# A change to a kernel

A Trainium2 kernel in Tile for eight cores. Each change is traced through the code before it is run; then its result is given, and at the end why.

## The inputs

From the reference program:

~~~python
kernel_name = 'mk_macaron_d1_jaxref_r4_af0282'
~~~

The reference program's inputs, by name, type and shape, before any split over the cores:

~~~text
L0_attn_X: bfloat16 [4, 512, 512]
L0_attn_ln_w: bfloat16 [512]
L0_attn_ln_b: bfloat16 [512]
L0_attn_W_in: bfloat16 [512, 1536]
L0_attn_W_out: bfloat16 [512, 512]
L0_ffn_gate_w: bfloat16 [512, 64]
L0_ffn_bias: bfloat16 [64]
L0_ffn_w_gate: bfloat16 [64, 512, 192]
L0_ffn_w_up: bfloat16 [64, 512, 192]
L0_ffn_w_down: bfloat16 [64, 192, 512]
L0_ffn_ws_gate: bfloat16 [512, 192]
L0_ffn_ws_up: bfloat16 [512, 192]
L0_ffn_ws_down: bfloat16 [192, 512]
~~~

## The kernel

This version passes the check below. Lines that stand in the diff are not repeated here, as marked.

~~~python
import numpy as np
import concourse.bass as bass
from concourse import mybir
A = mybir.AluOpType
AF = mybir.ActivationFunctionType
AX = mybir.AxisListType
BF = mybir.dt.bfloat16
F32 = mybir.dt.float32
F16 = mybir.dt.float16
I32 = mybir.dt.int32
U32 = mybir.dt.uint32
ALL = [list(range(8))]
# ... lines 13 to 18 stand in the diff
    }
def _consts():
    p = np.arange(128)
# ... lines 22 to 28 stand in the diff
            for lo in range(8):
                S[hi * 8 + e, lo, lo, hi] = 1
    S = S.reshape(128, 768)
    diag = np.zeros((128, 8))
# ... lines 33 to 42 stand in the diff
    cos = np.repeat(np.cos(ang), 2, axis=1)
    sin = np.stack([-np.sin(ang), np.sin(ang)], axis=-1).reshape(512, 16)
    return np.concatenate([cos, sin], 1).astype(np.float32)
def kernel(tc, ins, outs):
    nc = tc.nc
    X = ins["L0_attn_X"].rearrange("b s d -> (b s) d")
    out = outs[0].rearrange("b s d -> (b s) d")
    pid = nc.partition_id()
    cst_d = nc.inline_tensor(_consts(), name="cst_tab")
    rope_d = nc.inline_tensor(_rope(), name="rope_tab")
    with (
        tc.sbuf_pool(name="w", bufs=1) as wp,
        tc.sbuf_pool(name="act", bufs=1) as ap,
        tc.sbuf_pool(name="work", bufs=2) as wk,
# ... lines 57 to 64 stand in the diff
        ones = cst[:, 256:384]
# ... lines 66 to 72 stand in the diff
        nc.sync.dma_start(out=biasb[:], in_=ins["L0_ffn_bias"][:].unsqueeze(0).broadcast_to([128, 64]))
        wsg = wp.tile([128, 4, 192], BF, name="wsg")
        wsu = wp.tile([128, 4, 192], BF, name="wsu")
        wsd = wp.tile([96, 2, 512], BF, name="wsd")
# ... lines 77 to 110 stand in the diff
        nc.vector.tensor_copy(bias[:, 0], biasb[:])
        lnw = wp.tile([128, 2, 4], F32, name="lnw")
        nc.vector.tensor_copy(lnw[:], lnwb[:])
        x = ap.tile([128, 2, 512], F32, name="x0")
        nc.vector.tensor_copy(x[:], x0b[:])
        def ln_stats(x, tag):
            st = wk.tile([128, 2, 6], F32, name="st" + tag, tag="st")
            mv = ap.tile([128, 2, 2], F32, name="mv" + tag, tag="mv")
            for t in range(2):
                nc.vector.bn_stats(st[:, t], x[:, t])
                nc.vector.bn_aggr(mv[:, t], st[:, t])
            ve = ap.tile([128, 2], F32, name="ve" + tag, tag="ve")
            rs = ap.tile([128, 2], F32, name="rs" + tag, tag="rs")
            nc.vector.tensor_scalar(ve[:], mv[:, :, 1], 1e-5, None, op0=A.add)
            nc.gpsimd.tensor_tensor(rs[:], in0=ve[:], in1=mhalf[:, 0:2], op=A.pow)
            return mv, rs
        def ffn(x, tag):
            with tc.sbuf_pool(name="ffn" + tag, bufs=1) as fp:
                return ffn_(x, tag, fp)
        def ffn_(x, tag, fp):
            mv, rs = ln_stats(x, tag)
            xn = wk.tile([128, 2, 512], F32, name="xn" + tag, tag="xn", bufs=1)
            xh = ap.tile([128, 2, 512], F16, name="xh" + tag, tag="xh")
            xl = wk.tile([128, 2, 512], F16, name="xl" + tag, tag="xl", bufs=1)
            for t in range(2):
                nc.vector.tensor_scalar(xn[:, t], x[:, t], mv[:, t, 0:1], rs[:, t:t + 1], op0=A.subtract, op1=A.mult)
                nc.scalar.copy(xh[:, t], xn[:, t])
                nc.vector.tensor_tensor(xl[:, t], in0=xn[:, t], in1=xh[:, t], op=A.subtract)
            xg = dp.tile([2048, 512], F16, name="xg" + tag)
# ... lines 140 to 147 stand in the diff
                for src, dst in ((xh, xT), (xl, xTl)):
                    for t in range(2):
                        pt = ps.tile([128, 4, 128], F16, name="pt", tag="pt")
                        for c in range(4):
                            nc.tensor.transpose(pt[:, c], src[:, t, c::4], ident)
                        eng = nc.vector if src is xh else nc.scalar
                        if src is xh:
                            nc.vector.tensor_copy(dst[:, :, t * 128:(t + 1) * 128], pt[:])
                        else:
                            nc.scalar.copy(dst[:, :, t * 128:(t + 1) * 128], pt[:])
                lg = ps.tile([128, 2, 64], F32, name="lg", tag="lg", bufs=1)
                for t in range(2):
                    n = 0
                    for src in (xT, xTl):
                        for c in range(4):
                            nc.tensor.matmul(lg[:, t], lhsT=src[:, c, t * 128:(t + 1) * 128], rhs=gw[:, c], start=(n == 0), stop=(n == 7))
                            n += 1
                th = wk.tile([128, 2, 64], F32, name="th", tag="th")
                nc.scalar.activation(th[:], lg[:], AF.Tanh, scale=0.5)
                hs = ap.tile([96, 2, 256], F16, name="hs" + tag, tag="hs")
                sgs = wk.tile([96, 2, 256], F16, name="sgs", tag="sgs")
                for c2 in range(2):
                    psg = ps.tile([96, 2, 256], F32, name="psg", tag="psg")
                    for gi, w in enumerate((wsg, wsu)):
                        for c in range(4):
                            nc.tensor.matmul(psg[:, gi], lhsT=w[:, c, c2::2], rhs=xT[:, c], start=(c == 0), stop=(c == 3))
                    nc.scalar.activation(sgs[:, c2], psg[:, 0], AF.Silu)
                    nc.vector.scalar_tensor_tensor(hs[:, c2], in0=psg[:, 1], scalar=0.5, in1=sgs[:, c2], op0=A.mult, op1=A.mult)
            s = wk.tile([128, 2, 64], F32, name="s", tag="s")
            nc.vector.tensor_scalar(s[:], th[:], 0.5, 0.5, op0=A.mult, op1=A.add)
            sb = wk.tile([128, 2, 64], F32, name="sb", tag="sb")
            nc.vector.tensor_tensor(sb[:], in0=s[:], in1=bias[:].broadcast_to([128, 2, 64]), op=A.add)
            g8 = wk.tile([128, 16, 8], F32, name="g8", tag="g8")
            for g in range(16):
                nc.vector.max(g8[:, g], sb[:].rearrange("p t (g e) -> p (t g) e", e=8)[:, g])
            gs = wk.tile([128, 2, 8], F32, name="gs", tag="gs")
            nc.vector.tensor_tensor(gs[:].rearrange("p t g -> p (t g)"), in0=g8[:, :, 0], in1=g8[:, :, 1], op=A.add)
            gm8 = wk.tile([128, 2, 8], F32, name="gm8", tag="gm8")
            gm = wk.tile([128, 2, 8], F32, name="gm", tag="gm")
            gneg = wk.tile([128, 2, 8], F32, name="gneg", tag="gneg")
            tmp = wk.tile([128, 2, 64], F32, name="tmp", tag="tmp")
            t8 = wk.tile([128, 2, 8], F32, name="t8", tag="t8")
            wm = wk.tile([128, 2, 64], F32, name="wm", tag="wm")
            ws = wk.tile([128, 2], F32, name="wsum", tag="wsum")
            snd = wk.tile([128, 8, 2, 2, 8], F16, name="snd", tag="snd")
            for t in range(2):
                nc.vector.max(gm8[:, t], gs[:, t])
                nc.vector.tensor_scalar(gm[:, t], gs[:, t], gm8[:, t, 3:4], None, op0=A.is_ge)
                nc.vector.tensor_scalar(gneg[:, t], gm[:, t], 1.0, 1.0e6, op0=A.subtract, op1=A.mult)
                v = lambda a: a[:, t].rearrange("p (g e) -> p g e", e=8)
                b8 = lambda a: a[:, t].unsqueeze(2).broadcast_to([128, 8, 8])
                nc.vector.tensor_tensor(v(tmp), in0=v(sb), in1=b8(gm), op=A.mult)
                nc.vector.tensor_tensor(v(tmp), in0=v(tmp), in1=b8(gneg), op=A.add)
                nc.vector.max(t8[:, t], tmp[:, t])
                nc.vector.tensor_scalar(snd[:, :, t, 1, :], v(tmp), t8[:, t, 5:6], None, op0=A.is_ge)
                nc.vector.scalar_tensor_tensor(wm[:, t], in0=tmp[:, t], scalar=t8[:, t, 5:6], in1=s[:, t], op0=A.is_ge, op1=A.mult, accum_out=ws[:, t:t + 1])
            wr = wk.tile([128, 2], F32, name="wr", tag="wr")
            nc.vector.reciprocal(wr[:], ws[:])
            for t in range(2):
                nc.vector.tensor_scalar(snd[:, :, t, 0, :], wm[:, t].rearrange("p (g e) -> p g e", e=8), wr[:, t:t + 1], 1.25, op0=A.mult, op1=A.mult)
            rcv = ap.tile([128, 8, 2, 2, 8], F16, name="rcv" + tag, tag="rcv")
            with tc.collective(replica_groups=ALL, shared_outs=[rcv[:]], sems=1, stream="rt") as cc:
                (recv,) = cc.sems
                inc = cc.remote_dma_broadcast_einops(
# ... lines 212 to 267 stand in the diff
                    xe = wk.tile([128, 4, 96], F16, name="xe", tag="xe", bufs=3)
                    nc.vector.tensor_copy(xe[:], pt[:])
                    gu = ps.tile([96, 4, 96], F32, name="gu", tag="gu")
# ... lines 271 to 314 stand in the diff
                return attn_(x, tp)
        def attn_(x, tp):
            mv, rs = ln_stats(x, "a")
            r2 = tp.tile([128, 2], F32, name="r2")
            t2 = tp.tile([128, 2], F32, name="t2")
            nc.vector.tensor_tensor(t2[:], in0=rs[:], in1=rs[:], op=A.mult)
            nc.vector.tensor_tensor(t2[:], in0=t2[:], in1=mv[:, :, 1], op=A.mult)
            nc.vector.tensor_scalar(t2[:], t2[:], 1e-5, None, op0=A.add)
            nc.gpsimd.tensor_tensor(r2[:], in0=t2[:], in1=mhalf[:, 0:2], op=A.pow)
            nc.vector.tensor_tensor(r2[:], in0=r2[:], in1=rs[:], op=A.mult)
            z1 = tp.tile([128, 2, 512], F32, name="z1")
            z2 = tp.tile([128, 2, 512], F16, name="z2")
            for t in range(2):
                nc.vector.tensor_scalar(z2[:, t], x[:, t], mv[:, t, 0:1], r2[:, t:t + 1], op0=A.subtract, op1=A.mult)
                nc.vector.tensor_scalar(z1[:, t], x[:, t], mv[:, t, 0:1], rs[:, t:t + 1], op0=A.subtract, op1=A.mult)
            xz = tp.tile([128, 2, 512], F32, name="xz")
            nc.gpsimd.tensor_tensor(xz[:], in0=x[:], in1=z1[:], op=A.add)
            xaT = tp.tile([128, 4, 256], F16, name="xaT")
            with tc.psum_pool(name="psD", bufs=2) as ps:
                for t in range(2):
                    pt = ps.tile([128, 4, 128], F16, name="pt", tag="pt")
                    for c in range(4):
                        nc.tensor.transpose(pt[:, c], z2[:, t, c::4], ident)
                    for c in range(4):
                        if c % 2:
                            nc.vector.tensor_scalar(xaT[:, c, t * 128:(t + 1) * 128], pt[:, c], lnw[:, 0, c:c + 1], lnw[:, 1, c:c + 1], op0=A.mult, op1=A.add)
                        else:
                            nc.scalar.activation(xaT[:, c, t * 128:(t + 1) * 128], pt[:, c], AF.Identity, scale=lnw[:, 0, c:c + 1], bias=lnw[:, 1, c:c + 1])
            ag = dp.tile([8, 128, 1024], F16, name="ag")
            with tc.collective(replica_groups=ALL, shared_outs=[ag[:]], sems=1, stream="ag") as cc:
# ... lines 345 to 350 stand in the diff
            KT = tp.tile([128, 4, 512], F16, name="KT")
            V = tp.tile([128, 4, 16, 33], F16, name="V")
            nc.gpsimd.memset(V[:, :, :, 32:33], 1.0)
            with tc.psum_pool(name="psF", bufs=2) as ps:
                def rope(src, tab, dstT, col):
                    q16 = wk.tile([128, 16, 32], F16, name="q16", tag="q16")
                    sv = src[:].rearrange("p (h d) -> p h d", d=32)
                    ta = wk.tile([128, 16, 16], F32, name="ta", tag="ta")
                    tb = wk.tile([128, 16, 16], F32, name="tb", tag="tb")
                    nc.scalar.copy(q16[:, :, 16:32], sv[:, :, 16:32])
                    nc.vector.tensor_tensor(ta[:], in0=sv[:, :, 0:16], in1=tab[:, 0:16].unsqueeze(1).broadcast_to([128, 16, 16]), op=A.mult)
                    for k in range(2):
                        nc.vector.tensor_tensor(tb[:, :, k::2], in0=sv[:, :, 1 - k:16:2], in1=tab[:, 16 + k:32:2].unsqueeze(1).broadcast_to([128, 16, 8]), op=A.mult)
                    nc.vector.tensor_tensor(q16[:, :, 0:16], in0=ta[:], in1=tb[:], op=A.add)
                    pt = ps.tile([128, 4, 128], F16, name="ptq", tag="ptq")
                    for c in range(4):
                        nc.tensor.transpose(pt[:, c], q16[:, 4 * c:4 * c + 4].rearrange("p h d -> p (h d)"), ident)
                    nc.scalar.copy(dstT[:, :, col:col + 128], pt[:])
                for t in range(2):
                    pq = ps.tile([128, 512], F32, name="pq", tag="pq")
                    for c in range(4):
                        nc.tensor.matmul(pq[:], lhsT=xaT[:, c, t * 128:(t + 1) * 128], rhs=win[:, c, 0:512], start=(c == 0), stop=(c == 3))
                    rope(pq, ropeQ[:, t], QT, t * 128)
                for kt in range(4):
                    lh = [xp[:, kt // 2, c, (kt % 2) * 128:(kt % 2) * 128 + 128] for c in range(4)]
# ... lines 376 to 382 stand in the diff
                    nc.scalar.copy(V[:, kt, :, 0:32], pv[:].rearrange("p (h d) -> p h d", d=32))
            nms = []
            for k in range(2):
                nm = tp.tile([128, 2, 4, 32], F16, name=f"nm{k}")
# ... lines 387 to 424 stand in the diff
                    pt = ps.tile([128, 4, 128], F16, name="ptc", tag="ptc")
                    for c in range(4):
                        nc.tensor.transpose(pt[:, c], ctx[:, t, 4 * c:4 * c + 4].rearrange("p h d -> p (h d)"), ident)
                    cT = wk.tile([128, 4, 128], F16, name="cT", tag="cT")
                    nc.scalar.copy(cT[:], pt[:])
                    po = ps.tile([128, 512], F32, name="poo", tag="poo")
                    for c in range(4):
                        nc.tensor.matmul(po[:], lhsT=cT[:, c], rhs=wout[:, c], start=(c == 0), stop=(c == 3))
                    nc.vector.tensor_tensor(x2[:, t], in0=po[:], in1=xz[:, t], op=A.add)
            return x2
        x1 = ffn(x, "1")
# ... lines 436 to 446 stand in the diff
~~~

## The check

Each version is built for the chip and then run in the instruction-level simulator with its race detector on. The run must end, and the outputs must be finite and agree with the reference within bounds. A version can fail by a data race, a semaphore race, a deadlock, NaN or inf, wrong values, a read of memory that it has not written, or a refusal by the build. The simulator fills memory that was never written with NaN and refuses most reads of bytes that still belong to an earlier tile. Tile gives a tile its slot at its first write; tiles of one tag take their slots in the order in which the code first writes them, while other ready work may be reordered; a deadlock over slots is found when the kernel is built.

## Change 1, to the kernel above

~~~diff
--- before.py
+++ after.py
@@ -13,6 +13,7 @@
 M8 = ("core_a", "core_b", "hbm")
 def input_shard_spec():
     return {
+        "L0_attn_X": (("core_a", "core_b"), "hbm", None),
         "L0_ffn_w_gate": (M8, None, None),
         "L0_ffn_w_up": (M8, None, None),
         "L0_ffn_w_down": (M8, None, None),
@@ -22,7 +23,8 @@
     ident = np.eye(128)
     upper = (p[:, None] < p[None, :]).astype(np.float64)
     ones = np.ones((128, 128))
-    tok = (p[:, None, None] + 128 * np.arange(16)[None, :, None] + np.zeros((1, 1, 8))).reshape(128, 128)
+    i = np.arange(16)
+    tok = (1 + 2 * p[:, None, None] + (256 * (i // 2) + i % 2)[None, :, None] + np.zeros((1, 1, 8))).reshape(128, 128)
     S = np.zeros((128, 8, 8, 12))
     for hi in range(12):
         for e in range(8):
@@ -33,10 +35,7 @@
     for hi in range(12):
         for e in range(8):
             diag[hi * 8 + e, e] = 1
-    sel = np.zeros((128, 4, 128))
-    for j in range(4):
-        sel[j, j, :] = 1
-    return np.concatenate([ident, upper, ones, tok, S, diag, sel.reshape(128, 512)], 1).astype(np.float16)
+    return np.concatenate([ident, upper, ones, tok, S, diag], 1).astype(np.float16)
 def _rope():
     inv = 1.0 / 10000.0 ** (np.arange(0, 16, 2) / 16.0)
     ang = np.arange(512)[:, None] * inv[None, :]
@@ -57,8 +56,8 @@
         tc.tile_pool(name="dram", bufs=1, space=bass.MemoryType.DRAM) as dp,
     ):
         x0b = ap.tile([128, 2, 512], BF, name="x0b")
-        nc.sync.dma_start(out=x0b[:], in_=X[bass.ds(pid * 256, 256), :].rearrange("(t p) d -> p t d", p=128))
-        cst = wp.tile([128, 4 * 128 + 768 + 8 + 512], F16, name="cst")
+        nc.sync.dma_start(out=x0b[:], in_=X.rearrange("(p t) d -> p t d", t=2))
+        cst = wp.tile([128, 4 * 128 + 768 + 8], F16, name="cst")
         nc.scalar.dma_start(out=cst[:], in_=cst_d[:, :])
         ident = cst[:, 0:128]
         upper = cst[:, 128:256]
@@ -66,7 +65,6 @@
         tokc = cst[:, 384:512]
         Ssel = cst[0:96, 512:1280].rearrange("p (l s) -> p l s", l=8)
         diag = cst[0:96, 1280:1288]
-        sel = cst[0:4, 1288:1800].rearrange("p (j k) -> p j k", j=4)
         gw = wp.tile([128, 4, 64], BF, name="gw")
         nc.sync.dma_start(out=gw[:], in_=ins["L0_ffn_gate_w"].rearrange("(p c) e -> p c e", c=4))
         biasb = wp.tile([128, 64], BF, name="biasb")
@@ -77,34 +75,52 @@
         nc.sync.dma_start(out=wsg[:], in_=ins["L0_ffn_ws_gate"].rearrange("(p c) f -> p c f", c=4))
         nc.sync.dma_start(out=wsu[:], in_=ins["L0_ffn_ws_up"].rearrange("(p c) f -> p c f", c=4))
         nc.sync.dma_start(out=wsd[:], in_=ins["L0_ffn_ws_down"].rearrange("(p c) d -> p c d", c=2))
-        wg = wp.tile([128, 8, 4, 192], BF, name="wg")
-        wu = wp.tile([128, 8, 4, 192], BF, name="wu")
-        wd = wp.tile([96, 8, 2, 512], BF, name="wd")
-        wgv = ins["L0_ffn_w_gate"].rearrange("e (p c) f -> p e c f", c=4)
-        wuv = ins["L0_ffn_w_up"].rearrange("e (p c) f -> p e c f", c=4)
-        wdv = ins["L0_ffn_w_down"].rearrange("e (p c) d -> p e c d", c=2)
-        for h in range(2):
-            s = slice(4 * h, 4 * h + 4)
-            nc.sync.dma_start(out=wg[:, s], in_=wgv[:, s])
-            nc.sync.dma_start(out=wu[:, s], in_=wuv[:, s])
-            nc.sync.dma_start(out=wd[:, s], in_=wdv[:, s])
-        win = wp.tile([128, 4, 1536], BF, name="win")
-        nc.sync.dma_start(out=win[:], in_=ins["L0_attn_W_in"].rearrange("(p c) f -> p c f", c=4))
-        wout = wp.tile([128, 4, 512], BF, name="wout")
-        nc.sync.dma_start(out=wout[:], in_=ins["L0_attn_W_out"].rearrange("(c p) d -> p c d", p=128))
         lnwb = wp.tile([128, 2, 4], BF, name="lnwb")
         nc.sync.dma_start(out=lnwb[:, 0], in_=ins["L0_attn_ln_w"].rearrange("(p c) -> p c", c=4))
         nc.sync.dma_start(out=lnwb[:, 1], in_=ins["L0_attn_ln_b"].rearrange("(p c) -> p c", c=4))
-        ropeK = wp.tile([128, 4, 32], F32, name="ropeK")
-        nc.sync.dma_start(out=ropeK[:], in_=rope_d[:, :].rearrange("(k p) f -> p k f", p=128))
+        wg = [wp.tile([128, 4, 192], BF, name=f"wg{e}") for e in range(8)]
+        wu = [wp.tile([128, 4, 192], BF, name=f"wu{e}") for e in range(8)]
+        wd = [wp.tile([96, 2, 512], BF, name=f"wd{e}") for e in range(8)]
+        wgv = ins["L0_ffn_w_gate"].rearrange("e (p c) f -> e p c f", c=4)
+        wuv = ins["L0_ffn_w_up"].rearrange("e (p c) f -> e p c f", c=4)
+        wdv = ins["L0_ffn_w_down"].rearrange("e (p c) d -> e p c d", c=2)
+        zt = wp.tile([128, 512], F16, name="zt")
+        nc.gpsimd.memset(zt[:], 0.0)
+        ybuf = {(f, k): dp.tile([2144, 512], F16, name=f"y{f}{k}") for f in "12" for k in range(2)}
+        def gate(tile, dep):
+            idx = (slice(0, 1),) + tuple(slice(0, 1) for _ in tile.shape[1:])
+            nc.vector.tensor_copy(tile[idx], dep)
+        def load_expert(e, dep=None):
+            if dep is not None:
+                gate(wg[e], dep)
+            nc.sync.dma_start(out=wg[e][:], in_=wgv[e])
+            nc.sync.dma_start(out=wu[e][:], in_=wuv[e])
+            nc.sync.dma_start(out=wd[e][:], in_=wdv[e])
+        def zero(f, k, h, dep=None):
+            y = ybuf[(f, k)]
+            if dep is not None:
+                nc.vector.tensor_scalar(zt[0:1, 0:1], dep, 0.0, None, op0=A.mult)
+            nc.sync.dma_start(out=y[1024 * h:1024 * h + 1024].rearrange("(p q) d -> p q d", q=8), in_=zt[:].unsqueeze(1).broadcast_to([128, 8, 512]))
+            if h:
+                nc.sync.dma_start(out=y[2048:2144], in_=zt[0:96])
+        for e in range(2):
+            load_expert(e)
+        win = wp.tile([128, 4, 1536], BF, name="win")
+        wout = wp.tile([128, 4, 512], BF, name="wout")
+        ropeK = wp.tile([128, 2, 2, 32], F32, name="ropeK")
         ropeQ = wp.tile([128, 2, 32], F32, name="ropeQ")
-        nc.sync.dma_start(out=ropeQ[:], in_=rope_d[bass.ds((pid % 2) * 256, 256), :].rearrange("(k p) f -> p k f", p=128))
+        def load_attn(dep):
+            gate(win, dep)
+            nc.sync.dma_start(out=win[:], in_=ins["L0_attn_W_in"].rearrange("(p c) f -> p c f", c=4))
+            nc.sync.dma_start(out=ropeK[:], in_=rope_d[:, :].rearrange("(k p t) f -> p k t f", p=128, t=2))
+            nc.sync.dma_start(out=ropeQ[:], in_=rope_d[bass.ds((pid % 2) * 256, 256), :].rearrange("(p t) f -> p t f", t=2))
+            nc.sync.dma_start(out=wout[:], in_=ins["L0_attn_W_out"].rearrange("(c p) d -> p c d", p=128))
         iotaHi = wp.tile([128, 1, 12, 8], F16, name="iotaHi")
         nc.gpsimd.iota(iotaHi[:], pattern=[[0, 1], [1, 12], [0, 8]], base=0, channel_multiplier=0, allow_small_or_imprecise_dtypes=True)
         iotaLo = wp.tile([128, 8, 128], F16, name="iotaLo")
         nc.gpsimd.iota(iotaLo[:], pattern=[[1, 8], [0, 128]], base=0, channel_multiplier=0, allow_small_or_imprecise_dtypes=True)
-        iotaT = wp.tile([128, 2048], F16, name="iotaT")
-        nc.gpsimd.iota(iotaT[:], pattern=[[1, 2048]], base=0, channel_multiplier=0, allow_small_or_imprecise_dtypes=True)
+        dumi = wp.tile([96, 1], F32, name="dumi")
+        nc.gpsimd.iota(dumi[:], pattern=[[0, 1]], base=2049, channel_multiplier=1, allow_small_or_imprecise_dtypes=True)
         mhalf = wp.tile([128, 4], F32, name="mhalf")
         nc.vector.memset(mhalf[:], -0.5)
         bias = wp.tile([128, 1, 64], F32, name="bias")
@@ -140,8 +156,10 @@
             with tc.collective(replica_groups=ALL, shared_outs=[xg[:]], sems=1, stream="xg") as cc:
                 (recv,) = cc.sems
                 inc = cc.remote_dma_broadcast_einops(
-                    xg[:].rearrange("(q p) d -> p q d", p=128), xh[:], remote_sem=recv, repeat="R p t d -> S p (R t) d")
+                    xg[:].rearrange("(R p t) d -> R p (t d)", p=128, t=2), xh[:].rearrange("p t d -> p (t d)"), remote_sem=recv, repeat="R p f -> S R p f")
                 cc.wait_inc(recv, inc, acquire=[xg[:]])
+            if tag == "1":
+                load_expert(2, xh[0:1, 1, 0:1])
             xT = ap.tile([128, 4, 256], F16, name="xT" + tag, tag="xT")
             xTl = wk.tile([128, 4, 256], F16, name="xTl" + tag, tag="xTl", bufs=1)
             with tc.psum_pool(name="psA" + tag, bufs=2) as ps:
@@ -212,56 +230,94 @@
                     rcv[:].rearrange("p R t v e -> p R (t v e)"), snd[:].rearrange("p S t v e -> p S (t v e)"),
                     remote_sem=recv, rearrange="R p S f -> S p R f")
                 cc.wait_inc(recv, inc, acquire=[rcv[:]])
+            if tag == "1":
+                zero("1", 0, 0, snd[0:1, 0, 1, 0, 0:1])
+                zero("1", 0, 1)
+                load_expert(3)
+                load_expert(4)
             Mi = rcv[:].rearrange("p R t v e -> p (R t) v e")[:, :, 1]
             Wi = rcv[:].rearrange("p R t v e -> p (R t) v e")[:, :, 0]
+            M0 = rcv[:, :, 0, 1]
             idx = ap.tile([96, 8], I32, name="idx" + tag, tag="idx")
-            tokf = ap.tile([96, 8], F32, name="tokf" + tag, tag="tokf")
+            sidx = ap.tile([96, 8], I32, name="sidx" + tag, tag="sidx")
             wsl = ap.tile([96, 8], F32, name="wsl" + tag, tag="wsl")
             with tc.psum_pool(name="psB" + tag, bufs=1) as ps:
-                pos = ps.tile([128, 16, 8], F32, name="pos")
-                nc.tensor.matmul(pos[:], lhsT=upper, rhs=Mi, start=True, stop=False, skip_group_check=True)
-                for j in range(15):
-                    nc.tensor.matmul(pos[:, j + 1:16], lhsT=ones, rhs=Mi[:, j:j + 1].broadcast_to([128, 15 - j, 8]),
-                                     start=False, stop=(j == 14), skip_group_check=True)
+                Ms = wk.tile([128, 8, 1, 8], F16, name="Ms", tag="Ms")
+                nc.vector.tensor_tensor(Ms[:, :, 0], in0=M0, in1=rcv[:, :, 1, 1], op=A.add)
+                pos = ps.tile([128, 8, 2, 8], F32, name="pos")
+                nc.tensor.matmul(pos[:], lhsT=upper, rhs=Ms[:].broadcast_to([128, 8, 2, 8]), start=True, stop=False, skip_group_check=True)
+                nc.tensor.matmul(pos[:, :, 1], lhsT=ident, rhs=M0, start=False, stop=False, skip_group_check=True)
+                for j in range(7):
+                    nc.tensor.matmul(pos[:, j + 1:8], lhsT=ones, rhs=Ms[:, j:j + 1].broadcast_to([128, 7 - j, 2, 8]),
+                                     start=False, stop=(j == 6), skip_group_check=True)
+                mt = wk.tile([128, 1, 128], F16, name="mt", tag="mt")
+                nc.vector.tensor_tensor(mt[:, 0].rearrange("p (i e) -> p i e", e=8), in0=Mi, in1=tokc.rearrange("p (i e) -> p i e", e=8), op=A.mult)
+                ww = wk.tile([128, 1, 128], F16, name="ww", tag="ww")
+                nc.gpsimd.tensor_copy(ww[:, 0].rearrange("p (i e) -> p i e", e=8), Wi)
                 hi = wk.tile([128, 128], F32, name="hi", tag="hi")
-                posf = pos[:].rearrange("p i e -> p (i e)")
+                posf = pos[:].rearrange("p R t e -> p (R t e)")
                 nc.vector.tensor_scalar(hi[:], posf, -3.5, 0.125, op0=A.add, op1=A.mult)
-                nc.vector.tensor_scalar(hi[:], hi[:], 12582912.0, -12582912.0, op0=A.add, op1=A.add)
                 hi16 = wk.tile([128, 1, 128], F16, name="hi16", tag="hi16")
-                nc.vector.tensor_copy(hi16[:, 0], hi[:])
+                nc.vector.tensor_scalar(hi16[:, 0], hi[:], 12582912.0, -12582912.0, op0=A.add, op1=A.add)
                 lo16 = wk.tile([128, 1, 128], F16, name="lo16", tag="lo16")
-                nc.vector.scalar_tensor_tensor(lo16[:, 0], in0=hi[:], scalar=-8.0, in1=posf, op0=A.mult, op1=A.add)
-                mt = wk.tile([128, 1, 128], F16, name="mt", tag="mt")
-                mt_v = mt[:, 0].rearrange("p (i e) -> p i e", e=8)
-                nc.vector.tensor_tensor(mt_v, in0=Mi, in1=tokc.rearrange("p (i e) -> p i e", e=8), op=A.mult)
-                ww = wk.tile([128, 1, 128], F16, name="ww", tag="ww")
-                nc.vector.tensor_copy(ww[:, 0].rearrange("p (i e) -> p i e", e=8), Wi)
-                Am = wk.tile([128, 16, 12, 8], F16, name="Am", tag="Am", bufs=1)
-                nc.vector.tensor_tensor(Am[:], in0=hi16[:, 0].rearrange("p (i o e) -> p i o e", o=1, e=8).broadcast_to([128, 16, 12, 8]),
-                                        in1=iotaHi[:].broadcast_to([128, 16, 12, 8]), op=A.is_equal)
-                Bm = wk.tile([128, 8, 128], F16, name="Bm", tag="Bm", bufs=1)
-                nc.vector.tensor_tensor(Bm[:], in0=lo16[:].broadcast_to([128, 8, 128]), in1=iotaLo[:], op=A.is_equal)
-                Bv = wk.tile([128, 2, 8, 128], F16, name="Bv", tag="Bv", bufs=1)
-                nc.vector.tensor_tensor(Bv[:, 0], in0=Bm[:], in1=mt[:].broadcast_to([128, 8, 128]), op=A.mult)
-                nc.vector.tensor_tensor(Bv[:, 1], in0=Bm[:], in1=ww[:].broadcast_to([128, 8, 128]), op=A.mult)
-                D = ps.tile([96, 16, 8], F32, name="D")
-                Bvv = Bv[:].rearrange("p v l k -> p (v l) k")
-                for i in range(16):
-                    nc.tensor.matmul(D[:], lhsT=Am[:, i].rearrange("p h e -> p (h e)"), rhs=Bvv[:, :, i * 8:(i + 1) * 8], start=(i == 0), stop=(i == 15))
-                Dm = wk.tile([96, 2, 8, 8], F16, name="Dm", tag="Dm")
-                nc.vector.tensor_tensor(Dm[:].rearrange("p v l e -> p (v l) e"), in0=D[:], in1=diag.unsqueeze(1).broadcast_to([96, 16, 8]), op=A.mult)
-                ST = ps.tile([96, 2, 8], F32, name="ST")
-                for l in range(8):
-                    nc.tensor.matmul(ST[:], lhsT=Ssel[:, l], rhs=Dm[:, :, l, :], start=(l == 0), stop=(l == 7))
-                nc.vector.tensor_copy(idx[:], ST[:, 0])
-                nc.vector.tensor_copy(tokf[:], ST[:, 0])
-                nc.vector.tensor_copy(wsl[:], ST[:, 1])
-            Cs, os_ = [], []
-            Call = fp.tile([128, 8, 2048], F16, name="Call" + tag, tag="Cy")
+                nc.vector.scalar_tensor_tensor(lo16[:, 0], in0=hi16[:, 0], scalar=-8.0, in1=posf, op0=A.mult, op1=A.add)
+                hv = hi16[:, 0].rearrange("p (i o e) -> p i o e", o=1, e=8)
+                Am, Bm, Bv, Bw = [], [], [], []
+                for h in range(2):
+                    q = slice(8 * h, 8 * h + 8)
+                    c = slice(64 * h, 64 * h + 64)
+                    Bm.append(wk.tile([128, 8, 64], F16, name=f"Bm{h}", tag=f"Bm{h}", bufs=1))
+                    nc.vector.tensor_tensor(Bm[h][:], in0=lo16[:, :, c].broadcast_to([128, 8, 64]), in1=iotaLo[:, :, c], op=A.is_equal)
+                    Bv.append(wk.tile([128, 8, 64], F16, name=f"Bv{h}", tag=f"Bv{h}", bufs=1))
+                    nc.vector.tensor_tensor(Bv[h][:], in0=Bm[h][:], in1=mt[:, :, c].broadcast_to([128, 8, 64]), op=A.mult)
+                    Am.append(wk.tile([128, 8, 12, 8], F16, name=f"Am{h}", tag=f"Am{h}", bufs=1))
+                    nc.vector.tensor_tensor(Am[h][:], in0=hv[:, q].broadcast_to([128, 8, 12, 8]),
+                                            in1=iotaHi[:].broadcast_to([128, 8, 12, 8]), op=A.is_equal)
+                    Bw.append(wk.tile([128, 8, 64], F16, name=f"Bw{h}", tag=f"Bw{h}", bufs=1))
+                STs = []
+                for v, B in ((0, Bv), (1, Bw)):
+                    if v:
+                        for h in range(2):
+                            c = slice(64 * h, 64 * h + 64)
+                            nc.vector.tensor_tensor(Bw[h][:], in0=Bm[h][:], in1=ww[:, :, c].broadcast_to([128, 8, 64]), op=A.mult)
+                    D = ps.tile([96, 8, 8], F32, name=f"D{v}")
+                    for i in range(16):
+                        nc.tensor.matmul(D[:], lhsT=Am[i // 8][:, i % 8].rearrange("p h e -> p (h e)"), rhs=B[i // 8][:, :, (i % 8) * 8:(i % 8) * 8 + 8], start=(i == 0), stop=(i == 15))
+                    Dm = wk.tile([96, 8, 8], F16, name=f"Dm{v}", tag=f"Dm{v}")
+                    nc.vector.tensor_tensor(Dm[:], in0=D[:], in1=diag.unsqueeze(1).broadcast_to([96, 8, 8]), op=A.mult)
+                    ST = ps.tile([96, 8], F32, name=f"ST{v}")
+                    for l in range(8):
+                        nc.tensor.matmul(ST[:], lhsT=Ssel[:, l], rhs=Dm[:, l, :], start=(l == 0), stop=(l == 7))
+                    if v:
+                        nc.vector.tensor_copy(wsl[:], ST[:])
+                    else:
+                        nc.vector.tensor_scalar(idx[:], ST[:], -1.0, 0.0, op0=A.add, op1=A.max)
+                        emp = wk.tile([96, 8], F32, name="emp", tag="emp")
+                        nc.vector.tensor_scalar(emp[:], ST[:], 0.0, dumi[:, 0:1], op0=A.is_equal, op1=A.mult)
+                        nc.vector.scalar_tensor_tensor(sidx[:], in0=ST[:], scalar=-1.0, in1=emp[:], op0=A.add, op1=A.add)
+            y = [ybuf[(tag, k)] for k in range(2)]
+            yr = [fp.tile([128, 8, 1024], F16, name=f"yr{k}" + tag, tag=f"yr{k}") for k in range(2)]
+            x1 = ap.tile([128, 2, 512], F32, name="x1" + tag)
             with tc.psum_pool(name="psE" + tag, bufs=2) as ps:
+                ges = []
+                def gather(e):
+                    ge = wk.tile([96, 512], F16, name="ge", tag="ge", bufs=5)
+                    nc.gpsimd.indirect_dma_start(ge[:], None, xg[:], bass.IndirectOffsetOnAxis(ap=idx[:, e:e + 1].bitcast(U32), axis=0))
+                    ges.append(ge)
+                py = ps.tile([128, 2, 512], F32, name="py", tag="py", bufs=1)
+                for t in range(2):
+                    for c2 in range(2):
+                        nc.tensor.matmul(py[:, t], lhsT=hs[:, c2, t * 128:(t + 1) * 128], rhs=wsd[:, c2], start=(c2 == 0), stop=False)
+                def a2a(k):
+                    with tc.collective(replica_groups=ALL, shared_outs=[yr[k][:]], sems=1, stream=f"y{k}") as cc:
+                        (recv,) = cc.sems
+                        inc = cc.remote_dma_broadcast_einops(
+                            yr[k][:], y[k][0:2048].rearrange("(S p t) d -> p S (t d)", p=128, t=2), remote_sem=recv, rearrange="R p S f -> S p R f")
+                        cc.wait_inc(recv, inc, acquire=[yr[k][:]])
+                for e in range(4):
+                    gather(e)
                 for e in range(8):
-                    ge = wk.tile([96, 512], F16, name="ge", tag="ge", bufs=4)
-                    nc.gpsimd.indirect_dma_start(ge[:], None, xg[:], bass.IndirectOffsetOnAxis(ap=idx[:, e:e + 1].bitcast(U32), axis=0))
+                    ge = ges[e]
                     pt = ps.tile([128, 4, 96], F16, name="pte", tag="pte")
                     for c in range(4):
                         nc.tensor.transpose(pt[:, c], ge[:, c::4], ident[0:96, 0:96])
@@ -271,44 +327,43 @@
                     for gi, w in enumerate((wg, wu)):
                         for c2 in range(2):
                             for c in range(4):
-                                nc.tensor.matmul(gu[:, gi * 2 + c2], lhsT=w[:, e, c, c2::2], rhs=xe[:, c], start=(c == 0), stop=(c == 3))
+                                nc.tensor.matmul(gu[:, gi * 2 + c2], lhsT=w[e][:, c, c2::2], rhs=xe[:, c], start=(c == 0), stop=(c == 3))
                     sg = wk.tile([96, 2, 96], F16, name="sg", tag="sg", bufs=3)
                     nc.scalar.activation(sg[:], gu[:, 0:2], AF.Silu)
                     hT = wk.tile([96, 2, 96], F16, name="hT", tag="hT", bufs=3)
                     nc.vector.tensor_tensor(hT[:], in0=gu[:, 2:4], in1=sg[:], op=A.mult)
                     po = ps.tile([96, 512], F32, name="po", tag="po")
                     for c2 in range(2):
-                        nc.tensor.matmul(po[:], lhsT=hT[:, c2], rhs=wd[:, e, c2], start=(c2 == 0), stop=(c2 == 1))
-                    oe = fp.tile([96, 512], F16, name=f"oe{e}" + tag, tag=f"oe{e}")
+                        nc.tensor.matmul(po[:], lhsT=hT[:, c2], rhs=wd[e][:, c2], start=(c2 == 0), stop=(c2 == 1))
+                    oe = wk.tile([96, 512], F16, name="oe", tag="oe", bufs=4)
                     nc.scalar.activation(oe[:], po[:], AF.Copy, scale=wsl[:, e:e + 1])
-                    C = Call[0:96, e]
-                    nc.vector.tensor_scalar(C, iotaT[0:96], tokf[:, e:e + 1], None, op0=A.is_equal)
-                    Cs.append(C)
-                    os_.append(oe)
-            ysnd = fp.tile([128, 16, 512], F16, name="ysnd" + tag, tag="ysnd")
-            yrcv = fp.tile([128, 8, 1024], F16, name="yrcv" + tag, tag="Cy")
-            x1 = ap.tile([128, 2, 512], F32, name="x1" + tag)
-            with tc.psum_pool(name="psC" + tag, bufs=4) as ps:
-                for i in range(16):
-                    py = ps.tile([128, 512], F32, name="py", tag="py")
-                    for e in range(8):
-                        nc.tensor.matmul(py[:], lhsT=Cs[e][:, i * 128:(i + 1) * 128], rhs=os_[e][:], start=(e == 0), stop=(e == 7))
-                    if i % 2:
-                        nc.scalar.copy(ysnd[:, i], py[:])
-                    else:
-                        nc.vector.tensor_copy(ysnd[:, i], py[:])
-                with tc.collective(replica_groups=ALL, shared_outs=[yrcv[:]], sems=1, stream="y") as cc:
-                    (recv,) = cc.sems
-                    inc = cc.remote_dma_broadcast_einops(
-                        yrcv[:], ysnd[:].rearrange("p (S t) d -> p S (t d)", t=2), remote_sem=recv, rearrange="R p S f -> S p R f")
-                    cc.wait_inc(recv, inc, acquire=[yrcv[:]])
+                    k = e // 4
+                    nc.gpsimd.indirect_dma_start(y[k][:], bass.IndirectOffsetOnAxis(ap=sidx[:, e:e + 1].bitcast(U32), axis=0), oe[:], None, compute_op=A.add)
+                    if e + 4 < 8:
+                        gather(e + 4)
+                    if tag == "1":
+                        d = xe[0:1, 0, 0:1]
+                        if e == 0:
+                            zero("1", 1, 0, d)
+                        elif e == 1:
+                            load_expert(5, d)
+                        elif e == 2:
+                            zero("1", 1, 1, d)
+                        elif e == 3:
+                            load_expert(6, d)
+                        elif e == 4:
+                            load_expert(7, d)
+                        elif e == 7:
+                            load_attn(d)
+                    if e == 3:
+                        a2a(0)
+                a2a(1)
+                for k in range(2):
+                    for t in range(2):
+                        for R in range(8):
+                            nc.tensor.matmul(py[:, t], lhsT=ident, rhs=yr[k][:, R, t * 512:(t + 1) * 512], start=False, stop=(k == 1 and R == 7))
                 for t in range(2):
-                    py = ps.tile([128, 512], F32, name="py", tag="py")
-                    for c2 in range(2):
-                        nc.tensor.matmul(py[:], lhsT=hs[:, c2, t * 128:(t + 1) * 128], rhs=wsd[:, c2], start=(c2 == 0), stop=False)
-                    for R in range(8):
-                        nc.tensor.matmul(py[:], lhsT=ident, rhs=yrcv[:, R, t * 512:(t + 1) * 512], start=False, stop=(R == 7))
-                    nc.vector.tensor_tensor(x1[:, t], in0=py[:], in1=x[:, t], op=A.add)
+                    nc.vector.tensor_tensor(x1[:, t], in0=py[:, t], in1=x[:, t], op=A.add)
             return x1
         def attn(x):
             with tc.sbuf_pool(name="attn", bufs=1) as tp:
@@ -345,6 +400,9 @@
                 (recv,) = cc.sems
                 inc = cc.remote_dma_broadcast_einops(ag[:], xaT[:].rearrange("p c t -> p (c t)"), remote_sem=recv, repeat="R p f -> S R p f")
                 cc.wait_inc(recv, inc, acquire=[ag[:]])
+            for k in range(2):
+                for h in range(2):
+                    zero("2", k, h, xaT[0:1, 3, 255:256] if k + h == 0 else None)
             xp = tp.tile([128, 2, 4, 256], F16, name="xp")
             nc.sync.dma_start(out=xp[:].rearrange("p r c t -> p r (c t)"), in_=ag[bass.ds((pid // 2) * 2, 2)].rearrange("r p f -> p r f"))
             QT = tp.tile([128, 4, 256], F16, name="QT")
@@ -376,7 +434,7 @@
                     pq = ps.tile([128, 512], F32, name="pq", tag="pq")
                     for c in range(4):
                         nc.tensor.matmul(pq[:], lhsT=lh[c], rhs=win[:, c, 512:1024], start=(c == 0), stop=(c == 3))
-                    rope(pq, ropeK[:, kt], KT, kt * 128)
+                    rope(pq, ropeK[:, kt // 2, kt % 2], KT, kt * 128)
                     pv = ps.tile([128, 512], F32, name="pv", tag="pv")
                     for c in range(4):
                         nc.tensor.matmul(pv[:], lhsT=lh[c], rhs=win[:, c, 1024:1536], start=(c == 0), stop=(c == 3))
@@ -387,38 +445,65 @@
                 nc.gpsimd.memset(nm[:], 0.0)
                 nms.append(nm)
             ctx = tp.tile([128, 2, 16, 32], F16, name="ctx")
-            with tc.psum_pool(name="psG", bufs=2) as ps:
-                for ch in range(4):
-                    mx = wk.tile([128, 2, 4], F32, name="mx", tag="mx")
+            mxs = [tp.tile([128, 2, 4], F32, name=f"mx{ch}") for ch in range(4)]
+            with tc.psum_pool(name="psG", bufs=3) as ps, tc.manual_schedule(engines={mybir.EngineType.PE}):
+                def smax(ch, j):
+                    r = slice(32 * j, 32 * j + 32)
                     for qt in range(2):
-                        for j in range(4):
-                            r = slice(32 * j, 32 * j + 32)
-                            sm = ps.tile([128, 512], F32, name="sm", tag="sm")
-                            nc.tensor.matmul(sm[:], lhsT=QT[r, ch, qt * 128:(qt + 1) * 128], rhs=KT[r, ch], start=True, stop=True, tile_position=(32 * j, 0))
-                            nc.vector.reduce_max(mx[:, qt, j:j + 1], sm[:], axis=AX.X)
+                        sm = ps.tile([128, 512], F32, name="sm", tag="sm")
+                        nc.tensor.matmul(sm[:], lhsT=QT[r, ch, qt * 128:(qt + 1) * 128], rhs=KT[r, ch], start=True, stop=True, tile_position=(32 * j, 0))
+                        nc.vector.reduce_max(mxs[ch][:, qt, j:j + 1], sm[:], axis=AX.X)
+                def negmax(ch):
                     nm = nms[ch % 2]
-                    nc.vector.tensor_scalar(nm[:, :, :, 0], mx[:], -1.0, None, op0=A.mult)
+                    nc.vector.tensor_scalar(nm[:, :, :, 0], mxs[ch][:], -1.0, None, op0=A.mult)
                     pn = ps.tile([128, 2, 128], F16, name="pn", tag="pn", bufs=1)
                     for qt in range(2):
                         nc.tensor.transpose(pn[:, qt], nm[:, qt].rearrange("p j k -> p (j k)"), ident)
                     nmT = wk.tile([128, 256], F16, name="nmT", tag="nmT")
-                    nc.vector.tensor_copy(nmT[:], pn[:].rearrange("p a b -> p (a b)"))
-                    pv = ps.tile([128, 2, 4, 33], F32, name="pvo", tag="pvo", bufs=1)
-                    for j in range(4):
-                        r = slice(32 * j, 32 * j + 32)
-                        sT = ps.tile([128, 4, 256], F32, name="sT", tag="sT")
+                    nc.scalar.copy(nmT[:], pn[:].rearrange("p a b -> p (a b)"))
+                    return nmT
+                def scores(ch, j, nmT):
+                    r = slice(32 * j, 32 * j + 32)
+                    P = wk.tile([128, 4, 256], F16, name="P", tag="P", bufs=3)
+                    for hk in range(2):
+                        sT = ps.tile([128, 2, 256], F32, name="sT", tag="sT")
+                        for kk in range(2):
+                            kt = 2 * hk + kk
+                            nc.tensor.matmul(sT[:, kk], lhsT=ones[32 * j:32 * j + 1], rhs=nmT[32 * j:32 * j + 1], start=True, stop=False, tile_position=(32 * j, 0))
+                            nc.tensor.matmul(sT[:, kk], lhsT=KT[r, ch, kt * 128:(kt + 1) * 128], rhs=QT[r, ch], start=False, stop=True, tile_position=(32 * j, 0))
+                        nc.scalar.activation(P[:, 2 * hk:2 * hk + 2], sT[:], AF.Exp, scale=float(1.0 / np.sqrt(32.0)))
+                    return P
+                def pvmul(ch, j, P, pv):
+                    for qt in range(2):
                         for kt in range(4):
-                            nc.tensor.matmul(sT[:, kt], lhsT=ones[32 * j:32 * j + 1], rhs=nmT[32 * j:32 * j + 1], start=True, stop=False, tile_position=(32 * j, 0))
-                            nc.tensor.matmul(sT[:, kt], lhsT=KT[r, ch, kt * 128:(kt + 1) * 128], rhs=QT[r, ch], start=False, stop=True, tile_position=(32 * j, 0))
-                        P = wk.tile([128, 4, 256], F16, name="P", tag="P")
-                        nc.scalar.activation(P[:], sT[:], AF.Exp, scale=float(1.0 / np.sqrt(32.0)))
-                        for qt in range(2):
-                            for kt in range(4):
-                                nc.tensor.matmul(pv[:, qt, j], lhsT=P[:, kt, qt * 128:(qt + 1) * 128], rhs=V[:, kt, 4 * ch + j], start=(kt == 0), stop=(kt == 3))
+                            nc.tensor.matmul(pv[:, qt, j], lhsT=P[:, kt, qt * 128:(qt + 1) * 128], rhs=V[:, kt, 4 * ch + j], start=(kt == 0), stop=(kt == 3))
+                def norm(ch, pv):
                     rc = wk.tile([128, 2, 4], F32, name="rc", tag="rc")
                     nc.vector.reciprocal(rc[:], pv[:, :, :, 32])
                     for qt in range(2):
                         nc.vector.tensor_tensor(ctx[:, qt, 4 * ch:4 * ch + 4], in0=pv[:, qt, :, 0:32], in1=rc[:, qt].unsqueeze(2).broadcast_to([128, 4, 32]), op=A.mult)
+                for j in range(4):
+                    smax(0, j)
+                pend = None
+                for ch in range(4):
+                    nxt = ch + 1 < 4
+                    if nxt:
+                        smax(ch + 1, 0)
+                    nmT = negmax(ch)
+                    if pend:
+                        pvmul(*pend)
+                        norm(pend[0], pend[3])
+                        pend = None
+                    pv = ps.tile([128, 2, 4, 33], F32, name="pvo", tag="pvo", bufs=1)
+                    for j in range(4):
+                        if nxt and j:
+                            smax(ch + 1, j)
+                        P = scores(ch, j, nmT)
+                        if pend:
+                            pvmul(*pend)
+                        pend = (ch, j, P, pv)
+                pvmul(*pend)
+                norm(pend[0], pend[3])
             x2 = ap.tile([128, 2, 512], F32, name="x2")
             with tc.psum_pool(name="psH", bufs=2) as ps:
                 for t in range(2):
@@ -436,11 +521,13 @@
         x2 = attn(x1)
         x3 = ffn(x2, "2")
         xo = ap.tile([128, 2, 512], BF, name="xo")
-        nc.scalar.copy(xo[:], x3[:])
         with tc.sbuf_pool(name="fin", bufs=1) as fnp:
-            fin = fnp.tile([128, 8, 1024], BF, name="fin")
-            with tc.collective(replica_groups=ALL, shared_outs=[fin[:]], sems=1, stream="fin") as cc:
-                (recv,) = cc.sems
-                inc = cc.remote_dma_broadcast_einops(fin[:], xo[:].rearrange("p t d -> p (t d)"), remote_sem=recv, repeat="R p f -> S p R f")
-                cc.wait_inc(recv, inc, acquire=[fin[:]])
-            nc.sync.dma_start(out=out.rearrange("(q p) d -> p q d", p=128), in_=fin[:].rearrange("p R (t d) -> p (R t) d", t=2))
+            ov = out.rearrange("(R p t) d -> p R t d", p=128, t=2)
+            for t in range(2):
+                fin = fnp.tile([128, 8, 512], BF, name=f"fin{t}")
+                nc.scalar.copy(xo[:, t], x3[:, t])
+                with tc.collective(replica_groups=ALL, shared_outs=[fin[:]], sems=1, stream=f"fin{t}") as cc:
+                    (recv,) = cc.sems
+                    inc = cc.remote_dma_broadcast_einops(fin[:], xo[:, t], remote_sem=recv, repeat="R p f -> S p R f")
+                    cc.wait_inc(recv, inc, acquire=[fin[:]])
+                (nc.sync if t else nc.scalar).dma_start(out=ov[:, :, t], in_=fin[:])
~~~

### Trace

1. The diff, hunk by hunk.
 - Spec: `L0_attn_X` is sharded.
 - `_consts`: `tok` is renumbered and `sel` dropped; `cst` is now 1288 columns wide.
 - Loads: X is laid out `(p t)`, with per-expert `wg/wu/wd` tiles, `zt`, four DRAM `ybuf` tiles, `gate`, `load_expert`, `zero` and `load_attn`; `iotaT` gives way to `dumi`.
 - ffn: `xg` rows become `(R p t)`. psB has `pos`, `D0/D1`, `ST0/ST1`, plus `sidx`. psE has a two-bank `py`, scatter-adds into `y[k]` and two `a2a` collectives.
 - attn: new rope index, `zero("2")`, and software-pipelined psG with PE in manual order.
 - End: two `fin` collectives.

2. Does each core still hold its own rows? The old load took `pid * 256`, 256 rows. With 2048 rows over eight cores, the spec splits b by core_a and core_b and s by hbm, the same order as M8. The shard flattens to 256 rows and `"(p t) d -> p t d", t=2` gives [128,2,512]. The pair use `pid // 2` and rope use `pid % 2` agree with hbm being innermost.

3. Does token numbering agree everywhere? `xg` row is 256R+2p+t. `tok` for i=2R+t is 1+2p+256R+t. First: p=0,i=0 gives 1. Middle: p=5,i=7 gives 1+10+768+1=780, row 779 = 256·3+10+1. Last: p=127,i=15 gives 1+254+1792+1=2048, which is exact in fp16. `ropeK` is `(k p t)`, indexed `kt // 2, kt % 2`; `xp[:, kt // 2, c, (kt % 2)*128...]` holds r and t in the same sense. `ov` is `(R p t)`. All agree, and no causal mask depends on key order.

4. `cst` columns: 4·128+768+8=1288; `diag` ends at 1288. Is `sel` read anywhere? Every omitted line is in the diff, and none uses it.

5. Slot positions. First matmul: `upper` times `Ms` for both t, start=True. Then `ident` times M0 adds this partition's t=0 mark to t=1. Loop j=0 adds all of R=0 to R=1..7; j=6 adds R=6 to R=7. That is an exclusive prefix in (R,p,t) order. Only the first matmul starts, over all 128 columns (512 B, one bank), so the PSUM rule on `has_written` lets the later ones accumulate. Rounding: pos 0 gives -0.4375 to 0, pos 7 gives 0.4375 to 0, pos 8 gives 0.5625 to 1. `lo16` is then pos-8·hi.

6. Dispatch tables. `Am[h]` holds i=8h..8h+7, and `c` takes the matching 64 columns, so `Am[i // 8][:, i % 8]` and columns `(i % 8) * 8` pair up. Unselected tokens have `mt` and `ww` zero. `Bw[h]` is made in the first loop but written in the v=1 branch, before its matmuls. psB has five tiles at one bank each.

7. Indices. A filled slot: ST=tok, `idx`=`sidx`=tok-1. An empty slot: ST=0, `idx`=max(-1,0)=0, `emp`=2049+p, `sidx`=2048+p, at most 2143. `ybuf` has 2144 rows, so it stays in bounds. `scalar_tensor_tensor` has one PSUM tensor, ST, and `emp` in SBUF, which is legal. Could a destination repeat in one scatter, where the Trainium skill's DMA page says additions are lost? Real tokens occur once per expert, and the dummies differ by partition. Each names its row once.

8. Is every `y` row written before it is added to? `zero(f,k,0)` covers rows 0–1023 (128·8); h=1 covers 1024–2047 and 2048–2143. `("1",0)` is issued after the rt collective, before the loop. `("1",1)` comes at e=0 and e=2, before the first k=1 scatter at e=4. Family "2" is zeroed after the ag collective, before `ffn(x2, "2")`. `zt` is memset; each gate writes its element as a finite value times 0.

9. Accumulates on the same bytes: four scatters hit `y[0]`, and completion order on the queue is not given. All name the tile `y[k][:]`, so Tile sees write after write and puts waits between them; `a2a(0)` after e=3 reads the same tile. An empty slot carries `wsl`=0, so it adds 0 to its dummy row.

10. Rotation of `ge`: `gather(0..3)` fill four of five slots. At e=0, `gather(4)` takes the fifth. At e=1, `gather(5)` needs ge0, whose last reader is the e=0 transpose. At e=3, `gather(7)` needs ge2, done at e=2. No cycle. `oe` has four slots, each freed by its scatter.

11. Weights: wg0, wg1 early; wg2 after xg; 3 and 4 after rt; 5 at e=1, 6 at e=3, 7 at e=4; `win`, `wout` and the ropes at e=7. Each precedes its first reader in code. `gate` writes one element, then the full DMA overwrites it. Shapes: `tile[idx]` on a 3-D tile is [1,1,1], while `xh[0:1, 1, 0:1]` and `xe[0:1, 0, 0:1]` are [1,1]. Would the build refuse the ranks? One element on each side on one partition; the Trainium skill does not say, and no printed line shows a rank check. It remains a residual risk. fp16 to bf16 on VectorE is an ordinary converting copy.

12. psE banks: pte 2, gu 2 (1536 B each), po 2, py 4096 B = 2; total 8. In `py`, t=0 and t=1 lie in separate banks, each started only at c2=0. Accumulation resumes after the loop with start=False; no other tile shares these banks, so no start clears their bits. The last add is k=1,R=7, then VectorE reads `py[:, t]`.

13. `a2a`: the source is `(S p t)` to `p S (t d)`, giving `yr[p,R,(t d)]` with t·512 slices, matching x. The source is DRAM and the destination SBUF, an ordinary DMA direction. Space: `Call`, `ysnd` and `iotaT` go; `yr` is 32 KiB, so the sum shrinks.

14. psG: sm 3, sT 3 (2 KiB each), pn 1, pvo 1 = 8 banks. PE order for ch=0: four smax, then smax(1,0), transposes, then scores j=0; the j=1 round runs smax(1,1), scores, pvmul j=0. For ch=1, the pending j=3 product and `norm` come before the new `pv` is first written by its j=0 pvmul, so one pvo slot is enough. Does a pvmul start wipe finished sums? It clears bits, not data, and each four-matmul group ends before the next. `P` has three slots with two live. `nmT` has two slots. The last ch skips smax and the trailing pvmul and norm finish. `mxs[ch]` is full before `negmax(ch)`: j=3 of ch+1 is issued in the ch round.

15. Could row tiles of different j collide in a bank? Each `sm` and `sT` is its own tile, and two live tiles share no bank; the K=1 and K=32 matmuls of one group share row tile 32j.

16. End: `fin0` and `fin1` are 8 KiB each. `ov[:, :, t]` is [128,8,512], matching. Streams differ.

17. Weighing: no wrong number or missing order was found. The riskiest new access is the chain of scatter-adds into `y[k]`, closed by unique `sidx` rows, the earlier `zero` calls and whole-tile dependencies. The rank mismatch in `gate` is the main uncertainty left. The forecast is a pass.

Verdict before the run: it passes the check (chance of passing: 77 in 100).

### Result

The version passed the check.

## Why change 1 passed

A near version read memory that it had not written, or went out of bounds:

~~~text
concourse.bass_interp.WorkerFailure: Worker process crashed during simulation: 1 (exit code 1), 2 (exit code 1), 3 (exit code 1), 4 (exit code 1), 5 (exit code 1), 6 (exit code 1), 7 (exit code 1)
Worker 1 raised ValueError: indirect scatter repeats destination indices within one instruction (index: positions) {206: [42, 50], 218: [66, 74], 302: [16, 69], 338: [29, 34]} with compute_op=add: trn2 combines the initial value with ONE of those positions' data, not all of them; destination indices must be unique within an indirect DMA
ant_traceback:   File "test.py", line 546, in test_kernel
_ret = kernel(tc, ins, outs)
[cut]
~~~

From that version to this one:

~~~diff
--- before.py
+++ after.py
@@ -122,6 +122,4 @@
         dumi = wp.tile([96, 1], F32, name="dumi")
         nc.gpsimd.iota(dumi[:], pattern=[[0, 1]], base=2049, channel_multiplier=1, allow_small_or_imprecise_dtypes=True)
-        zmat = wp.tile([128, 128], F16, name="zmat")
-        nc.gpsimd.memset(zmat[:], 0.0)
         mhalf = wp.tile([128, 4], F32, name="mhalf")
         nc.vector.memset(mhalf[:], -0.5)
@@ -248,7 +246,6 @@
                 nc.vector.tensor_tensor(Ms[:, :, 0], in0=M0, in1=rcv[:, :, 1, 1], op=A.add)
                 pos = ps.tile([128, 8, 2, 8], F32, name="pos")
-                nc.tensor.matmul(pos[:, :, 1], lhsT=ident, rhs=M0, start=True, stop=False, skip_group_check=True)
-                nc.tensor.matmul(pos[:, :, 0], lhsT=zmat[:], rhs=M0, start=True, stop=False, skip_group_check=True)
-                nc.tensor.matmul(pos[:], lhsT=upper, rhs=Ms[:].broadcast_to([128, 8, 2, 8]), start=False, stop=False, skip_group_check=True)
+                nc.tensor.matmul(pos[:], lhsT=upper, rhs=Ms[:].broadcast_to([128, 8, 2, 8]), start=True, stop=False, skip_group_check=True)
+                nc.tensor.matmul(pos[:, :, 1], lhsT=ident, rhs=M0, start=False, stop=False, skip_group_check=True)
                 for j in range(7):
                     nc.tensor.matmul(pos[:, j + 1:8], lhsT=ones, rhs=Ms[:, j:j + 1].broadcast_to([128, 7 - j, 2, 8]),
~~~

The riskiest place is the `pos` accumulation, since `idx` and `sidx` come from it and every scatter-add row must be unique. The PSUM page of the Trainium skill gives the rule: a first matmul clears the written-bits of the whole bank in the quadrants it writes, not the data, and a later non-first matmul overwrites where the bit is clear.

The passing code starts once: `nc.tensor.matmul(pos[:], lhsT=upper, ..., start=True, ...)` covers all 128 columns. `pos[:, :, 1]` with `ident`, and the seven `ones` matmuls, then add.

The near version started twice in that bank: `pos[:, :, 1]` with `ident`, then `pos[:, :, 0]` with `zmat`. The second start cleared the bits of the t=1 columns, so the following `upper` matmul with `start=False` overwrote the `ident` term there. A t=1 token then lost its partition's t=0 mark. Where one partition's two tokens both chose an expert, both got the same position, so their table entries summed in one slot and another slot was left without its token.

The message shows the result: repeated destination indices inside one scatter with `compute_op=add`. The indices fit sums that coincide with other entries: for R=0 the two tokens of partition p sum to row 4p+2, and 206, 218, 302 and 338 are that row for p = 51, 54, 75 and 84.

On a chip. No chip run of this version is shown, and a pass in the simulator leaves that open.

The trace in hindsight. The forecast was right. Step 5 decided it: one start over all 128 columns (512 B), then accumulation; step 7's unique rows rest on it. The near run confirms that a second start in that bank spoils the positions. Step 9 holds: the four scatters all name `y[k][:]`, and `a2a` reads `y[k][0:2048]`, which overlaps all real rows of the same tile. Step 12's "`py` ... started only at c2=0" holds: the two halves are separate 2048 B banks. The pass settles step 11's doubt, an [1,1] source copied into [1,1,1]: the build took it. Step 2 rested on the spec's flattening of the input, which no printed line defines; the pass bears it out.

To carry over. When several matmuls build sums in one PSUM bank that later non-starting matmuls still add to, check that only the first one issued there starts; before those sums are finished, a second start on other columns of the same bank and quadrants makes the next non-starting matmul onto their columns overwrite the earlier partial sums.
